# A change to a kernel

A Trainium2 kernel in raw Bass. Each change is traced through the code before it is run; then its result is given, and at the end why.

## The inputs

The reference program's inputs, by name, type and shape:

~~~text
x: float32 [16, 64, 256]
ctx_2048: float32 [16, 64, 256]
mask_BxS2_bk0: bool [16, 64]
g_xattn: float32 [2]
g_ffn: float32 [2]
L0_xattn_w: float32 [256]
L0_xattn_u: float32 [256]
L0_ffn_w_gate_up: float32 [2048, 256]
L0_ffn_w_proj: float32 [256, 1024]
L1_ffn_weight: float32 [256, 256]
L1_ffn_weight_scale: float32 []
L1_ffn_bias: float32 [256]
~~~

## The kernel

This version passes the check below. Parts that the changes do not touch are left out, as marked.

~~~python
from contextlib import ExitStack
import concourse.bass as bass
from concourse import mybir
from concourse.alu_op_type import AluOpType as ALU
ACT = mybir.ActivationFunctionType
AX_X = mybir.AxisListType.X
F32 = mybir.dt.float32
BF16 = mybir.dt.bfloat16
FP16 = mybir.dt.float16
U16 = mybir.dt.uint16
U32 = mybir.dt.uint32
U8 = mybir.dt.uint8
P = 128
LN_EPS = 1e-5
RMS_EPS = 2.0 ** -23
# ... lines 16 to 21 stand in the diff
BONUS_CAP = 60.0
FP8_MAX = 448.0
FP8_SCALE_MIN = 1e-7
FP8_LEAST_NORMAL = 2.0 ** -6
FP8_MAGIC = 1.5 * 2.0 ** 20
MASKED = 1e30
def gated_blocks(nc, x, ctx_in, mask, g_xattn, g_ffn, w_decay, u_bonus, w_gate_up, w_proj,
                 w_lin, w_lin_scale, b_lin, out):
    B, T, C = x.shape
    H = w_proj.shape[1]
    NTOK = B * T
    TILES = NTOK // P
    CHUNKS = 2
    TPC = TILES // CHUNKS
    CT = TPC * P
    BPC = B // CHUNKS
    CH = C // P
    HT = H // P
    RG = 4
    PAIRS = 6
    PARTS = [(0, TPC, 2), (TPC, 2, 7), (TPC + 2, 2, 6)]
    PART_UNITS = [(0, HT), (HT, HT // 2), (HT + HT // 2, HT // 2)]
    UNITS = 2 * HT
    XT_COUNT = (CH, CH + 1, CH + 2)
    XT_BANK = (3, 7)
    MIX_BANK = (2, 3, 4)
    MSQ_BANK = (2, 7, 4)
    GU_PAIRS = 4
    assert (C, T, H, CT) == (256, 64, 1024, 512)
    with ExitStack() as ctx:
        def sb(name, shape, dt=F32):
            return ctx.enter_context(nc.sbuf_tensor(name, shape, dt))
# ... lines 54 to 59 stand in the diff
        ctxT = sb("ctxT", [P, CH, NTOK])
        wgu_raw = sb("wgu_raw", [P, RG, 4, C])
        wp_raw = sb("wp_raw", [P, 2, H])
        wlin_raw = sb("wlin_raw", [P, 2, C])
        wT = sb("wT", [P, PAIRS, 1024], BF16)
        wabs = sb("wabs", [P, PAIRS, 1024], BF16)
        wscale = sb("wscale", [P, PAIRS, 1024], BF16)
        wmask = sb("wmask", [P, 2, 1024], BF16)
        wsign = sb("wsign", [P, 2, 1024], BF16)
        ident = sb("ident", [P, P])
        sign_bits = sb("sign_bits", [P, 1], U32)
        group_ones = sb("group_ones", [P, P], BF16)
        group_pick = sb("group_pick", [P, 2], BF16)
        ones_col = sb("ones_col", [P, 1])
        minus_half = sb("minus_half", [P, TPC])
        t_row = sb("t_row", [1, CT])
        wu_rows = sb("wu_rows", [2, C])
        ngrow = sb("ngrow", [1, C])
        b_row = sb("b_row", [1, C])
        bg_row = sb("bg_row", [1, C])
        bias_bc = sb("bias_bc", [P, C])
        g_row = sb("g_row", [1, 8])
        ones_row = sb("ones_row", [1, P])
        ones_row_b = sb("ones_row_b", [1, T], BF16)
        masked_bias = sb("masked_bias", [P, 1])
# ... lines 85 to 94 left out
        dec = sb("dec", [P, CH, BPC * (T + 1)])
        kv = sb("kv", [P, CHUNKS * CH, 2, BPC, T + 1])
        sums = sb("sums", [P, CHUNKS * CH, 2, BPC, T + 1])
# ... lines 98 to 115 left out
        mask_add = sb("mask_add", [P, TILES, T])
        valid = sb("valid", [P, TILES])
        sc = sb("sc", [P, TILES, T])
        scs = sb("scs", [P, TILES, T])
# ... lines 120 to 123 left out
        E = sb("E", [P, TILES, P])
        wls = sb("wls", [P, 1])
        wls_tg = sb("wls_tg", [P, 1])
        wl = sb("wl", [P, CH, C])
        wl_parts = sb("wl_parts", [P, 3, CH, C], BF16)
# ... lines 129 to 133 left out
        h0 = wgu_raw.rearrange("p g r c -> p (g r c)").rearrange("p (j t) -> p j t", j=HT)
        h1 = sums.rearrange("p k w b t -> p (k w b t)")[:, 0:HT * CT].rearrange("p (j t) -> p j t", j=HT)
        hidden = (h0, h1)
        wpf = wscale[:, 0:4, :].rearrange("p a b -> p (a b)").bitcast(F32).rearrange("p (a b) -> p a b", a=2)
        xqt = kv.rearrange("p k w b t -> p (k w b t)")[:, CH * NTOK:2 * CH * NTOK].rearrange("p (k t) -> p k t", k=4)
        qT = kv.rearrange("p k w b t -> p (k w b t)")[:, 0:CH * NTOK].rearrange("p (c n) -> p c n", c=CH)
        ET = wp_raw[:, 0, :]
        wl_res = wp_raw[:, 1, :].rearrange("p (a c o) -> p a c o", a=2, c=CH)
        xqe = wmask.rearrange("p b (k t) -> p (b k) t", k=2)
        xqm = wsign.rearrange("p b (k t) -> p (b k) t", k=2)
        squares = [sq[:, 0, :], sq[:, 1, :], y[:, 0, :], y[:, 1, :]]
        xn3T = den.rearrange("p (a b) t -> p a (b t)", a=CH)
        xq = wabs[:, 0:2, :]
        warm = sil[:, 1, :].bitcast(BF16)
# ... lines 148 to 155 stand in the diff
        warm_ready = sem("warm_ready")
        in_mask = sem("in_mask")
        in_bias = sem("in_bias")
        mask_row = sem("mask_row")
        mask_ps_ready = sem("mask_ps_ready")
        mask_ready = sem("mask_ready")
        cols_ps = sem("cols_ps")
        ident_0 = sem("ident_0")
        ident_ready = sem("ident_ready")
        const_ready = sem("const_ready")
        group_0 = sem("group_0")
        group_ready = sem("group_ready")
        edges_ready = sem("edges_ready")
        dec_0 = sem("dec_0")
# ... lines 170 to 175 left out
        vT_ready = sem("vT_ready")
        kT_ready = sem("kT_ready")
        ctxT_ready = sem("ctxT_ready")
        G_ready = sem("G_ready")
# ... lines 180 to 184 left out
        y_ready = sem("y_ready")
        yT_ready = sem("yT_ready")
        res_ready = [sem(f"res_ready{i}") for i in range(4)]
        mv_ready = [sem(f"mv_ready{i}") for i in range(4)]
        ve_ready = sem("ve_ready")
        rstd_ready = [sem(f"rstd_ready{i}") for i in range(4)]
        xn_ready = [sem(f"xn_ready{i}") for i in range(4)]
# ... lines 192 to 199 stand in the diff
        wq_ready = sem("wq_ready")
        aspread_ps = sem("aspread_ps")
        xnT_ps = sem("xnT_ps")
        xhi_ready = sem("xhi_ready")
        xlo_ready = sem("xlo_ready")
        gate_ps = sem("gate_ps")
        up_ps = sem("up_ps")
# ... lines 207 to 239 left out
        xq_ready = sem("xq_ready")
        lin_ps = sem("lin_ps")
        fin_ready = sem("fin_ready")
        finv_ready = sem("finv_ready")
        xqb_ready = sem("xqb_ready")
        xqt_ready = sem("xqt_ready")
        out_done = sem("out_done")
# ... lines 247 to 254 stand in the diff
        QUANT_ORDER = (0, 1, 4, 2, 3, 5)
        def gu_bank(n, up):
            return 4 + 2 * (n % 2) + up if n < HT else 4 + (2 * (n - HT) + up) % 3
        def part_of(n):
            return 0 if n < HT else 1 + (n - HT) // (HT // 2)
        def added(n):
            return n - HT - part_of(n) + 1
# ... lines 262 to 270 left out
            return by_half(xqm[:, k, :])
        def xq_block(k):
            return xq[:, :, 2 * k * P:2 * (k + 1) * P]
        block = ctx.enter_context(nc.Block())
        @block.sync
        def _(sp):
            for q in range(2):
# ... lines 278 to 289 stand in the diff
                sp.dma_start(out_t[:, 2 * k:2 * k + 2, :], res[:, 2 * k:2 * k + 2, :]).then_inc(out_done, 16)
            sp.wait_ge(out_done, 64)
        @block.gpsimd
        def _(pool):
            own = [0]
            def link(ins):
                own[0] += 1
                ins.then_inc(own_p, 1)
                pool.wait_ge(own_p, own[0])
            pool.memset(ident[:, :], 0.0).then_inc(ident_0, 1)
            pool.wait_ge(ident_0, 1)
            pool.affine_select(out=ident[:, :], in_=ident[:, :], compare_op=ALU.not_equal, fill=1.0, base=0,
                               pattern=[[-1, P]], channel_multiplier=1).then_inc(ident_ready, 1)
            pool.memset(minus_half[:, :], -0.5)
            pool.memset(masked_bias[:, :], -MASKED)
            pool.memset(ones_row[:, :], 1.0)
            pool.memset(ones_row_b[:, :], 1.0)
# ... lines 307 to 312 stand in the diff
            pool.memset(dec.rearrange("p c (b t) -> p c b t", t=T + 1)[:, :, :, 0:1], 0.0).then_inc(dec_0, 1)
            pool.memset(E[:, :, :], 0.0)
            def power_and_shift(stage, first, n, count):
                tiles = slice(first, first + n)
                pool.wait_ge(mv_ready[stage], count)
                link(pool.tensor_scalar(ve[:, stage, tiles], mv[:, stage, tiles, 1], LN_EPS, 1.0, ALU.add, ALU.mult))
                link(pool.tensor_tensor(rstd[:, stage, tiles], ve[:, stage, tiles], minus_half[:, 0:n], ALU.pow))
                link(pool.tensor_scalar(nmean[:, tiles], mv[:, stage, tiles, 0], -1.0, 0.0, ALU.mult, ALU.add))
                pool.tensor_tensor(shift[:, tiles], nmean[:, tiles], rstd[:, stage, tiles],
                                   ALU.mult).then_inc(rstd_ready[stage], 1)
            def power(stage, first, n, count):
                tiles = slice(first, first + n)
                pool.wait_ge(mv_ready[stage], count)
                link(pool.tensor_scalar(ve[:, stage, tiles], mv[:, stage, tiles, 1], LN_EPS, 1.0, ALU.add, ALU.mult))
                pool.tensor_tensor(rstd[:, stage, tiles], ve[:, stage, tiles], minus_half[:, 0:n],
                                   ALU.pow).then_inc(rstd_ready[stage], 1)
            def add_bias(k, q):
                pool.wait_ge(xn_ready[3], q + 1)
                pool.tensor_tensor(res[:, 2 * k:2 * k + 2, :], res[:, 2 * k:2 * k + 2, :],
                                   bias_bc[:, :].unsqueeze(1).broadcast_to([P, 2, C]), ALU.add).then_inc(resb_ready, 1)
            power(0, 0, TPC, 1)
            pool.wait_ge(dec_0, 2)
            pool.wait_ge(decay_exp, 1)
# ... lines 336 to 342 stand in the diff
            pool.wait_ge(in_bias, 16)
            pool.tensor_scalar(bg_row[:, :], b_row[:, :], tg[0:1, 3:4], 0.0, ALU.mult, ALU.add).then_inc(bias_ready, 1)
            def sum_squares(n):
                q = part_of(n)
                first = PART_UNITS[q][0]
                pool.wait_ge(sq_ready, n + 1)
                if n == first + 1:
# ... lines 350 to 357 left out
            def part_power(stage, q):
                power(stage, PARTS[q][0], PARTS[q][1], q + 1)
# ... lines 360 to 363 left out
            for n in (HT + 1, HT + 2, HT + 3):
# ... lines 365 to 367 left out
            sum_squares(HT + 5)
            part_power(3, 0)
            sum_squares(HT + 6)
# ... lines 371 to 380 left out
        def _(act):
# ... lines 382 to 390 left out
            act.activation(mb_row.rearrange("a i s m -> a (i s m)"), m_row.rearrange("a i s m -> a (i s m)"),
                           ACT.Copy).then_inc(mask_row, 1)
            act.wait_ge(cols_ps, 1)
            act.activation(wls[:, :], wls_col, ACT.Copy)
            act.activation(tg[:, :], gate_cols, ACT.Tanh).then_inc(tg_ready, 1)
            def front_value(h, c):
                act.wait_ge(vT_ready, CH * h + c + 1)
                act.activation(ctxT[:, c, h * CT:(h + 1) * CT], ps[:, 2 + c, :], ACT.Copy).then_inc(ctxT_ready, 1)
            def front_key(k):
                act.wait_ge(kT_ready, k + 1)
                act.activation(kv[:, k, 0, :, 1:T + 1], ps[:, k % CH, :].rearrange("p (b t) -> p b t", t=T),
                               ACT.Exp).then_inc(G_ready, 1)
            def invert(k):
                act.wait_ge(den_ready, k + 1)
                act.activation(den[:, k, :], den[:, k, :], ACT.Ln).then_inc(ln_den, 1)
                act.wait_ge(ln_den, k + 1)
                act.activation(den[:, k, :], den[:, k, :], ACT.Exp, scale=-1.0).then_inc(inv_ready, 1)
            def ln_apply(stage, first, n, count):
                act.wait_ge(rstd_ready[stage], count)
                for i in range(first, first + n):
# ... lines 411 to 422 stand in the diff
                if g < CH:
                    act.activation(xhi[:, 0, g, :], ps[:, 2 + g, :], ACT.Copy).then_inc(xhi_ready, 1)
                else:
                    o = (g - CH) * 2 * P
                    act.activation(xhi[:, 1, :, o:o + 2 * P], by_half(ps[:, XT_BANK[g - CH], :]), ACT.Copy).then_inc(xhi_ready, 1)
            def mask_in():
                act.wait_ge(const_ready, 1)
                act.wait_ge(mask_ps_ready, 1)
                act.activation(mask_add.rearrange("p i m -> p (i m)"), mask_ps, ACT.Identity, scale=MASKED,
                               bias=masked_bias[:, 0:1]).then_inc(mask_ready, 1)
            front_value(0, 0)
            act.wait_ge(cols_ready, 2)
            act.activation(exp_out[:, :], exp_in[:, :], ACT.Exp).then_inc(decay_exp, 1)
            act.wait_ge(edges_ready, 1)
            front_key(0)
            front_value(0, 1)
# ... lines 439 to 465 stand in the diff
                if n >= 2:
                    act.wait_ge(h_ready, n - 1)
                act.activation(sil[:, n % 2, :], ps[:, gu_bank(n, 0), :], ACT.Silu).then_inc(sil_ready, 1)
            def square(n):
                act.wait_ge(h_ready, n + 1)
                if 4 <= n < HT + 3:
                    act.wait_ge(sq_used, n - 3)
                elif n == HT + 3:
                    act.wait_ge(msq_ps, 1)
                elif n >= HT + 4:
                    act.wait_ge(sqsum_ready, added(HT + 3))
                act.activation(squares[n % 4], hidden[n // HT][:, n % HT, :], ACT.Square).then_inc(sq_ready, 1)
            def project_weight(a):
                act.wait_ge(wq_ready, QUANT_ORDER.index(GU_PAIRS + a) + 1)
                act.activation(wpf[:, a, :], wT[:, GU_PAIRS + a, :], ACT.Copy).then_inc(wpf_ready, 1)
            def linear_weight():
                act.wait_ge(wlT_ps, 1)
                act.wait_ge(wls_ready, 1)
                act.activation(wl[:, :, :].rearrange("p c o -> p (c o)"), ps[:, 3, :], ACT.Copy, scale=wls_tg[:, 0:1])
                act.activation(wl_parts[:, 0, :, :].rearrange("p c o -> p (c o)"), ps[:, 3, :], ACT.Copy,
                               scale=wls_tg[:, 0:1]).then_inc(wl_f, 1)
            def bias_spread():
                act.wait_ge(bias_ps, 1)
                act.activation(bias_bc[:, :], ps[:, 0, 0:C], ACT.Copy).then_inc(bias_in, 1)
            def linear_middle():
                act.wait_ge(wl_rest, 1)
                act.activation(wl_parts[:, 1, :, :], wl_res[:, 0, :, :], ACT.Copy).then_inc(wl_mid, 1)
            def q_in(q):
                first, n, bank = PARTS[q]
                if q == 0:
                    for c in range(CH):
                        act.wait_ge(qT_ps, c + 1)
                        act.activation(qT[:, c, cols_of(q)], ps[:, bank + c, :], ACT.Copy).then_inc(qT_ready, 1)
                else:
                    act.wait_ge(qT_ps, XT_COUNT[q])
                    act.activation(qT[:, :, cols_of(q)], by_half(ps[:, bank, :]), ACT.Copy).then_inc(qT_ready, 1)
            def softmax_exp(q):
                act.wait_ge(scs_ready, q + 1)
                for s in range(2):
                    r = slice(64 * s, 64 * s + 64)
                    act.activation(E[r, tiles_of(q), 64 * s:64 * s + 64], scs[r, tiles_of(q), :], ACT.Exp).then_inc(E_ready, 1)
            def attn_in(q):
                first, n, bank = PARTS[q]
                act.wait_ge(ET_ps, q + 1)
                act.activation(ET[:, cols_of(q)], ps[:, bank + (q == 0), 0:n * P], ACT.Copy).then_inc(ET_ready, 1)
            def xn3_in(q):
                first, n, bank = PARTS[q]
                if q == 0:
                    for c in range(CH):
                        act.wait_ge(xn3T_ps, c + 1)
                        act.activation(xn3T[:, c, cols_of(q)], ps[:, bank + c, :], ACT.Copy).then_inc(xn3T_ready, 1)
                else:
                    act.wait_ge(xn3T_ps, XT_COUNT[q])
                    act.activation(xn3T[:, :, cols_of(q)], by_half(ps[:, bank, :]), ACT.Copy).then_inc(xn3T_ready, 1)
            for n in range(UNITS):
# ... lines 521 to 523 left out
                if n >= 1 and n not in (HT, HT + 4):
# ... lines 525 to 530 left out
                if n in (3, 5):
                    act.preload_act_table_set("natural_log_exp_and_others")
                    invert(2 + n // 5)
# ... lines 534 to 538 left out
                if n == HT + 3:
# ... lines 540 to 544 left out
                if n == HT + 4:
                    attn_in(0)
                    linear_middle()
                if n == HT + 5:
# ... lines 549 to 561 left out
            for k in range(4):
                act.activation(by_half(xqe[:, k, :]), xn3T[:, :, 2 * k * P:2 * (k + 1) * P], ACT.Copy,
                               scale=finv[:, 0:1]).then_inc(xqb_ready, 1)
            for k in range(4):
                act.wait_ge(lin_ps, k + 1)
                act.activation(res[:, 2 * k:2 * k + 2, :].rearrange("p i c -> p (i c)"), ps[:, k, :], ACT.Copy).then_inc(fin_ready, 1)
        @block.tensor
        def _(pe):
            def spread_rows():
                pe.wait_ge(in_w, 16)
                pe.wait_ge(in_rows, 64)
                for c in range(CH):
                    pe.matmul(ps[:, 6, 2 * c:2 * c + 2], wu_rows[0:2, c * P:(c + 1) * P], ident[0:2, 0:2], start=True, stop=True)
                pe.matmul(ps[:, 1, 4:9], ones_row[0:1, :], g_row[0:1, 0:5], start=True, stop=True).then_inc(cols_ps, 1)
            def spread_mask():
                pe.wait_ge(mask_row, 1)
                for half in range(2):
                    mm = pe.matmul(ps[64 * half:64 * half + 64, 7, :], ones_row_b[0:1, :], mb_row[0:1, :, half, :],
                                   start=True, stop=True)
                mm.then_inc(mask_ps_ready, 1)
            def front_values(h):
                pe.wait_ge(in_ctx[h], 16)
                for c in range(CH):
                    if h > 0:
                        pe.wait_ge(ctxT_ready, CH * (h - 1) + c + 1)
                    for i in range(TPC):
                        t = pe.transpose(ps[:, 2 + c, i * P:(i + 1) * P],
                                         ctx_sb[:, h * TPC + i, c * P:(c + 1) * P], ident[:, :])
                    t.then_inc(vT_ready, 1)
            def decay_row(h, c):
                if h == 0:
                    if c == 0:
                        pe.wait_ge(const_ready, 1)
                        pe.wait_ge(guard_row, 1)
                    if c == 1:
                        pe.wait_ge(tg_ready, 1)
                else:
                    pe.wait_ge(G_ready, CH * (h - 1) + c + 1)
# ... lines 600 to 636 stand in the diff
                pe.wait_ge(amax_ready, 1)
                pe.transpose(ps[:, 4, 0:P], amax1[:, :].broadcast_to([P, P]), ident[:, :]).then_inc(aspread_ps, 1)
            def y_back(h):
                bank = 2 + h
                pe.wait_ge(y_ready, CH * (h + 1))
                if h == 0:
                    pe.wait_ge(ctxT_ready, CHUNKS * CH)
                else:
                    pe.wait_ge(wl_f, 1)
                    pe.wait_ge(sil_ready, HT - 1)
                for i in range(TPC):
                    for c in range(CH):
                        o = (i % 2) * C + c * P
                        t = pe.transpose(ps[:, bank + i // 2, o:o + P], y[:, CH * h + c, i * P:(i + 1) * P], ident[:, :])
                    if i % 2:
# ... lines 652 to 658 stand in the diff
                    t.then_inc(xnT_ps, 1)
            def second_half_xT(g):
                pe.wait_ge(res_ready[1], 2 + g)
                pe.wait_ge(xn_ready[1], 1 + g)
                if g == 0:
                    pe.wait_ge(wl_f, 1)
                else:
                    pe.wait_ge(h_ready, HT)
                for c in range(CH):
                    for i in range(2):
                        o = c * 2 * P + i * P
                        t = pe.transpose(ps[:, XT_BANK[g], o:o + P], xn[:, TPC + 2 * g + i, c * P:(c + 1) * P], ident[:, :])
                t.then_inc(xnT_ps, 1)
            def part_T(stage, q, ready):
                first, n, bank = PARTS[q]
                if stage == 2:
                    pe.wait_ge(xn_ready[2], q + 1)
# ... lines 676 to 682 left out
                else:
                    pe.wait_ge(res_ready[3], q + 1)
                    if q == 0:
                        pe.wait_ge(xn_ready[3], 1)
                    else:
                        pe.wait_ge(xn_ready[3], q + 1)
                for c in range(CH):
                    for i in range(n):
                        b, o = (bank + c, i * P) if q == 0 else (bank, c * 2 * P + i * P)
                        t = pe.transpose(ps[:, b, o:o + P], xn[:, first + i, c * P:(c + 1) * P], ident[:, :])
                    if q == 0 or c == CH - 1:
                        t.then_inc(ready, 1)
            def gate_up(n):
                j = n % HT
                if n < HT:
# ... lines 698 to 700 left out
                if n == 1:
                    pe.wait_ge(wsc_raw, PAIRS)
                if n >= HT and n == PART_UNITS[part_of(n)][0]:
                    pe.wait_ge(xlo_ready, CH + part_of(n))
                for up in range(2):
                    bank = gu_bank(n, up)
                    if n >= HT:
# ... lines 708 to 716 left out
                    if n < HT:
                        blocks = [(j, 0, slice(0, CT), 0)]
                    else:
                        o = (part_of(n) - 1) * 2 * P
                        m = 2 * ((n - HT) % (HT // 2))
                        blocks = [(m, 0, slice(o, o + 2 * P), 1), (m + 1, 2 * P, slice(o, o + 2 * P), 1)]
                    for jj, d, cols, h in blocks:
                        p = 2 * (jj // 4) + up
                        out = ps[:, bank, d:d + cols.stop - cols.start]
                        for c in range(CH):
                            w = wT[:, p, c * 512 + (jj % 4) * P:c * 512 + (jj % 4 + 1) * P]
                            pe.matmul(out, w, xhi[:, h, c, cols], start=(c == 0), stop=False)
                            mm = pe.matmul(out, w, xlo[:, h, c, cols], start=False, stop=(c == CH - 1))
                    mm.then_inc(up_ps if up else gate_ps, 1)
            def project(n, halves=(0, 1)):
                q, j = part_of(n), n % HT
                if n == 0:
                    pe.wait_ge(bias_in, 1)
                if n == HT:
                    pe.wait_ge(res_ready[2], 1)
                pe.wait_ge(h_ready, n + 1)
                if q == 0:
                    pe.wait_ge(wpf_ready, 1 + j // 4)
                    for i in range(TPC):
                        o = (i % 2) * C
                        mm = pe.matmul(ps[:, i // 2, o:o + C], h0[:, j, i * P:(i + 1) * P],
                                       wpf[:, j // 4, (j % 4) * C:(j % 4 + 1) * C],
                                       start=(j == 0 and i % 2 == 0), stop=(j == HT - 1), skip_group_check=True)
                else:
                    m = 2 * ((n - HT) % (HT // 2))
                    for e in halves:
                        for i in range(2):
                            o = e * 2 * P + i * P
                            mm = pe.matmul(ps[:, q - 1, i * C:(i + 1) * C], h1[:, j, o:o + P],
                                           wpf[:, (m + e) // 4, ((m + e) % 4) * C:((m + e) % 4 + 1) * C],
                                           start=(m + e == 0 and i == 0), stop=(m + e == HT - 1), skip_group_check=True)
                if n + 1 == sum(PART_UNITS[q]) and halves[-1] == 1:
                    mm.then_inc(proj_ps, 1)
            def unit_squares(n):
                pe.wait_ge(sq_ready, n + 1)
                if n == 0:
                    pe.wait_ge(xlo_ready, CH)
                for i in range(TPC):
                    mm = pe.matmul(ps[:, MSQ_BANK[0], i:i + 1], squares[n % 4][:, i * P:(i + 1) * P], ones_col[:, :],
                                   start=(n == 0 and i == 0), stop=(n == HT - 1), skip_group_check=True)
                if n == HT - 1:
                    mm.then_inc(msq_ps, 1)
                else:
                    mm.then_inc(sq_used, 1)
            def square_sums(q, src, first, last):
                bank = MSQ_BANK[q]
                for i in range(2):
                    for o in (i * P, 2 * P + i * P):
                        mm = pe.matmul(ps[:, bank, i:i + 1], src[:, o:o + P], ones_col[:, :],
                                       start=(first and i == 0 and o == 0), stop=last, skip_group_check=True)
                if last:
                    mm.then_inc(msq_ps, 1)
            def sums_second():
                pe.wait_ge(sqsum_ready, added(HT + 3))
# ... lines 776 to 782 left out
            def scores(q):
                first, n, bank = PARTS[q]
                pe.wait_ge(qT_ready, XT_COUNT[q])
                for i in range(n):
                    for s in range(2):
                        r = (first + i) * P + 64 * s
                        for c in range(CH):
                            mm = pe.matmul(ps[64 * s:64 * s + 64, bank, i * T:(i + 1) * T],
                                           qT[:, c, r:r + 64], ctxT[:, c, r:r + 64],
                                           start=(c == 0), stop=(c == CH - 1))
                mm.then_inc(sc_ps, 1)
            def probs_back(q):
                first, n, bank = PARTS[q]
# ... lines 796 to 798 left out
                for i in range(n):
                    t = pe.transpose(ps[:, bank + (q == 0), i * P:(i + 1) * P], E[:, first + i, :], ident[:, :])
                t.then_inc(ET_ps, 1)
            def attend(q):
                first, n, bank = PARTS[q]
                pe.wait_ge(sc_read, q + 1)
                pe.wait_ge(ET_ready, q + 1)
                for i in range(n):
                    o = (i % 2) * C
                    mm = pe.matmul(ps[:, bank + i // 2, o:o + C], ET[:, (first + i) * P:(first + i + 1) * P],
                                   ctx_sb[:, first + i, :], start=True, stop=True)
                mm.then_inc(att_ps, 1)
            def linear_weight():
                pe.wait_ge(in_wlin, 16)
                for c in range(CH):
                    for o in range(2):
                        t = pe.transpose(ps[:, 3, c * C + o * P:c * C + (o + 1) * P],
                                         wlin_raw[:, o, c * P:(c + 1) * P], ident[:, :])
                t.then_inc(wlT_ps, 1)
            def bias_back():
                pe.wait_ge(bias_ready, 1)
                pe.wait_ge(G_ready, CHUNKS * CH)
                pe.matmul(ps[:, 0, 0:C], ones_row[0:1, :], bg_row[0:1, :], start=True, stop=True).then_inc(bias_ps, 1)
            def residual_back(k):
                pe.wait_ge(resb_ready, k + 1)
                pe.matmul(ps[:, k, :], ident[:, :], res[:, 2 * k:2 * k + 2, :].rearrange("p i c -> p (i c)"),
                          start=True, stop=False, skip_group_check=True)
            def dummies(n, bank):
                for _ in range(n):
                    pe.matmul(ps[:, bank, :], warm[:, 0:P], warm[:, 0:512], start=True, stop=True)
            def keep_warm(n, bank, data):
                for _ in range(n):
                    pe.matmul(ps[:, bank, :], group_ones[:, :], data[:, 0, 0:512], start=True, stop=True)
            pe.wait_ge(warm_ready, 1)
            dummies(WARM_FIRST, 7)
# ... lines 834 to 865 stand in the diff
            linear_weight()
            bias_back()
            gate_up(2)
            gate_up(3)
            project(0)
            unit_squares(0)
            project(1)
# ... lines 873 to 918 left out
            keep_warm(1, 5, wT)
# ... lines 920 to 922 left out
            keep_warm(4, 5, wT)
            part_T(2, 2, qT_ps)
            keep_warm(2, 5, wT)
# ... lines 926 to 928 left out
            keep_warm(2, 5, wT)
            probs_back(2)
            keep_warm(1, 5, wT)
# ... lines 932 to 934 left out
            keep_warm(8, 5, wT)
# ... lines 936 to 940 left out
            keep_warm(WARM_LAST, 5, wT)
            pe.wait_ge(wl_ready, 1)
            for k in range(4):
                pe.wait_ge(xq_ready, k + 1)
                for i in range(2):
                    n = 2 * k + i
                    for c in range(CH):
                        for part in range(3):
                            mm = pe.matmul(ps[:, k, i * C:(i + 1) * C], xq[:, c, n * P:(n + 1) * P],
                                           wl_parts[:, part, c, :], start=False, stop=(c == CH - 1 and part == 2),
                                           skip_group_check=True)
                mm.then_inc(lin_ps, 1)
                if 0 < k < 3:
                    keep_warm(WARM_BETWEEN, 5, wT)
        @block.vector
        def _(dve):
# ... lines 957 to 963 left out
            def ln_stats(stage, first, n):
                last = None
                for i in range(first, first + n):
                    if stage == 0 and i % 2 == 0 and i <= TPC:
# ... lines 968 to 975 left out
            def ln_apply(stage, first, n, count):
                dve.wait_ge(mv_ready[stage], count)
                dve.wait_ge(rstd_ready[stage], count)
                for i in range(first, first + n):
                    ins = dve.tensor_scalar(xn[:, i, :], res[:, i, :], mv[:, stage, i, 0:1], rstd[:, stage, i:i + 1],
                                            ALU.subtract, ALU.mult)
                ins.then_inc(xn_ready[stage], 1)
            def wkv(k):
                h, c = k // CH, k % CH
                v = ctxT[:, c, h * CT:(h + 1) * CT].rearrange("p (b t) -> p b t", t=T)
                def scan(w):
                    return dve.tensor_tensor_scan(sums[:, k, w, :, :].rearrange("p b t -> p (b t)"), dec[:, c, :],
                                                  kv[:, k, w, :, :].rearrange("p b t -> p (b t)"), 0.0, ALU.mult, ALU.add)
                def bonus_added(w):
                    return dve.scalar_tensor_tensor(out=ratio[:, w, k, :].rearrange("p (b t) -> p b t", t=T),
                                                    in0=kv[:, k, w, :, 1:T + 1], scalar=gain[:, c:c + 1],
                                                    in1=sums[:, k, w, :, 0:T], op0=ALU.mult, op1=ALU.add)
                dve.wait_ge(G_ready, k + 1)
# ... lines 994 to 997 left out
                gv = step(dve.tensor_tensor(kv[:, k, 1, :, 1:T + 1], kv[:, k, 0, :, 1:T + 1], v, ALU.mult))
# ... lines 999 to 1008 left out
            def residual(stage, first, n, bank, coef, count):
                for i in range(n):
                    o = (i % 2) * C
                    ins = dve.scalar_tensor_tensor(out=res[:, first + i, :], in0=ps[:, bank + i // 2, o:o + C],
                                                   scalar=coef(first + i), in1=res[:, first + i, :],
                                                   op0=ALU.mult, op1=ALU.add)
                ins.then_inc(res_ready[stage], 1)
                dve.wait_ge(res_ready[stage], count)
            def mix_out(q):
                dve.wait_ge(tg_ready, 1)
# ... lines 1019 to 1025 stand in the diff
                p, b = QUANT_ORDER[n], n % 2
                dve.wait_ge(wsc_raw, p + 1)
                after(step(dve.tensor_scalar(wscale[:, p, :], wscale[:, p, :], SCALE_MIN, None, ALU.max)))
                if n >= 2:
                    dve.wait_ge(wq_ready, n - 1)
                after(step(dve.tensor_tensor(wmask[:, b, :], wscale[:, p, :], wabs[:, p, :], ALU.subtract)))
                dve.tensor_tensor(wsign[:, b, :], wmask[:, b, :], wabs[:, p, :], ALU.is_lt)
                after(step(dve.tensor_tensor(wmask[:, b, :], wabs[:, p, :], wmask[:, b, :], ALU.add)))
                after(step(dve.tensor_tensor(wmask[:, b, :], wmask[:, b, :], wsign[:, b, :], ALU.mult)))
                dve.scalar_tensor_tensor(out=wT[:, p, :].bitcast(U32), in0=wT[:, p, :].bitcast(U32), scalar=sign_bits[:, 0:1],
# ... lines 1036 to 1045 left out
            def ffn_mul(n):
                dve.wait_ge(sil_ready, n + 1)
                dve.wait_ge(up_ps, n + 1)
                dve.tensor_tensor(hidden[n // HT][:, n % HT, :], ps[:, gu_bank(n, 1), :], sil[:, n % 2, :],
                                  ALU.mult).then_inc(h_ready, 1)
            def mean_square(q):
                dve.wait_ge(msq_ps, q + 1)
                dve.tensor_scalar(msq[:, tiles_of(q)], ps[:, MSQ_BANK[q], 0:PARTS[q][1]], 1.0 / H, RMS_EPS, ALU.mult,
# ... lines 1054 to 1060 left out
            def softmax_in(q):
                first, n, bank = PARTS[q]
                tiles = tiles_of(q)
                dve.wait_ge(sc_ps, q + 1)
                dve.scalar_tensor_tensor(out=sc[:, tiles, :], in0=ps[:, bank, 0:n * T].rearrange("p (i m) -> p i m", m=T),
                                         scalar=float(C) ** -0.5, in1=mask_add[:, tiles, :],
# ... lines 1067 to 1069 left out
                dve.tensor_tensor(scs[:, tiles, :], sc[:, tiles, :],
                                  smax[:, tiles].unsqueeze(2).broadcast_to([P, n, T]),
                                  ALU.subtract).then_inc(scs_ready, 1)
            def softmax_out(q):
                tiles = tiles_of(q)
                dve.wait_ge(E_ready, 2 * (q + 1))
                after(step(dve.tensor_reduce(ssum[:, tiles], E[:, tiles, :], AX_X, ALU.add)))
# ... lines 1077 to 1079 left out
            def attn_out(q):
                first, n, bank = PARTS[q]
                dve.wait_ge(att_ps, q + 1)
                residual(3, first, n, bank, lambda i: scoef[:, i:i + 1], q + 1)
# ... lines 1084 to 1092 left out
            def part_apply(stage, q):
                ln_apply(stage, PARTS[q][0], PARTS[q][1], q + 1)
            def greatest(q):
                first, n, _ = PARTS[q]
                dve.wait_ge(xn_ready[3], q + 1)
# ... lines 1098 to 1101 left out
            dve.memset(group_ones[:, :], 0.0)
            dve.memset(group_pick[:, :], 0.0).then_inc(group_0, 1)
            dve.wait_ge(group_0, 1)
            for s in range(2):
                dve.memset(group_ones[64 * s:64 * s + 64, 64 * s:64 * s + 64], 1.0)
# ... lines 1107 to 1110 left out
            ln_stats(0, 0, TPC)
            ln_apply(0, 0, TPC, 1)
            dve.wait_ge(cols_ps, 1)
            n1 = step(dve.tensor_scalar(guard[:, :], wcol, 0.0, None, ALU.max))
            dve.tensor_scalar(exp_in[:, 0:CH], wcol, 0.0, None, ALU.min).then_inc(cols_ready, 1)
            after(n1)
            after(step(dve.tensor_tensor(bonus[:, :], ucol, guard[:, :], ALU.add)))
            dve.tensor_scalar(exp_in[:, CH:2 * CH], bonus[:, :], BONUS_CAP, -BONUS_CAP, ALU.min,
                              ALU.max).then_inc(cols_ready, 1)
# ... lines 1120 to 1136 stand in the diff
            xn_low(1)
            quant(2)
            for n in range(UNITS):
                ffn_mul(n)
                if n == 1:
                    wkv(2)
                if n == 3:
# ... lines 1144 to 1236 left out
def kernel(**inputs):
# ... lines 1238 to 1243 left out
    for name in _INS:
# ... lines 1245 to 1248 left out
        args.append(nc.dram_tensor(f"in_{name}_dram", a.shape, _mybir.dt.from_np(a.dtype), kind="ExternalInput").ap())
    for i, (shape, dtype) in enumerate(_OUTS):
        dt = _mybir.dt.from_np(_np.dtype(dtype))
        args.append(nc.dram_tensor(f"out_{i}_dram", shape, dt, kind="ExternalOutput").ap())
# ... lines 1253 to 1256 left out
~~~

## The check

Each version is built for the chip and then run in the instruction-level simulator with its race detector on. The run must end, and the outputs must be finite and agree with the reference within bounds. A version can fail by a data race, a semaphore race, a deadlock, NaN or inf, wrong values, a read of memory that it has not written, or a refusal by the build. The simulator fills memory that was never written with NaN and refuses most reads of bytes that still belong to an earlier tile.

## Change 1, to the kernel above

~~~diff
--- before.py
+++ after.py
@@ -16,6 +16,8 @@
 GROUP = 64
 SCALE_MIN = 1e-8
 WARM_FIRST = 9
+WARM_SECOND = 4
+WARM_THIRD = 8
 WARM_FFN = 8
 WARM_LAST = 6
 WARM_BETWEEN = 3
@@ -54,6 +56,8 @@
         def sem(name):
             return ctx.enter_context(nc.semaphore(name))
         ps = ctx.enter_context(nc.psum_tensor("ps", [P, 8, 512], F32))
+        wgu_b = nc.dram_tensor("wgu_b", (2 * H, C), BF16)
+        wp_b = nc.dram_tensor("wp_b", (C, H), BF16)
         xs = sb("xs", [P, TILES, C])
         ctx_sb = sb("ctx_sb", [P, TILES, C])
         xn = sb("xn", [P, TILES, C])
@@ -148,8 +152,9 @@
         res = xs
         in_x = [sem(f"in_x{i}") for i in range(3)]
         in_ctx = [sem("in_ctx0"), sem("in_ctx1")]
-        in_wgu = [sem(f"in_wgu{i}") for i in range(RG)]
-        in_wp = sem("in_wp")
+        wgu_cast = [sem(f"wgu_cast{i}") for i in range(RG)]
+        wp_cast = sem("wp_cast")
+        in_wT = [sem(f"in_wT{i}") for i in range(PAIRS)]
         in_wlin = sem("in_wlin")
         in_w = sem("in_w")
         in_rows = sem("in_rows")
@@ -192,8 +197,6 @@
         xn_ready_act = sem("xn_ready_act")
         own_v = sem("own_v")
         own_p = sem("own_p")
-        wT_ps = sem("wT_ps")
-        wT_ready = sem("wT_ready")
         wabs_ready = sem("wabs_ready")
         wsum_ps = sem("wsum_ps")
         wsc_raw = sem("wsc_raw")
@@ -247,8 +250,8 @@
         x_t = x.rearrange("b t c -> (b t) c").rearrange("(i p) c -> p i c", p=P)
         ctx_t = ctx_in.rearrange("b t c -> (b t) c").rearrange("(i p) c -> p i c", p=P)
         out_t = out.rearrange("b t c -> (b t) c").rearrange("(i p) c -> p i c", p=P)
-        wgu_t = w_gate_up.rearrange("(g r p) c -> g p r c", g=RG, p=P)
-        wp_t = w_proj.rearrange("(d p) h -> p d h", p=P)
+        wgu_rows = w_gate_up.rearrange("(g r) c -> g r c", g=RG)
+        wgu_b_rows = wgu_b.rearrange("(g r) c -> g r c", g=RG)
         wlin_t = w_lin.rearrange("(o p) i -> p o i", p=P)
         mask_t = mask.rearrange("(a i two) m -> a i two m", a=1, two=2)
         ROW_GROUPS = [0, 2, 1, 3]
@@ -278,12 +281,17 @@
                 sp.dma_start(xs[:, 2 * q:2 * q + 2, :], x_t[:, 2 * q:2 * q + 2, :]).then_inc(in_x[q], 16)
             sp.dma_start(ctx_sb[:, 0:TPC, :], ctx_t[:, 0:TPC, :]).then_inc(in_ctx[0], 16)
             sp.dma_start(xs[:, TPC:TILES, :], x_t[:, TPC:TILES, :]).then_inc(in_x[2], 16)
-            g = ROW_GROUPS[0]
-            sp.dma_start(wgu_raw[:, g, :, :], wgu_t[g]).then_inc(in_wgu[g], 16)
             sp.dma_start(ctx_sb[:, TPC:TILES, :], ctx_t[:, TPC:TILES, :]).then_inc(in_ctx[1], 16)
-            for g in ROW_GROUPS[1:]:
-                sp.dma_start(wgu_raw[:, g, :, :], wgu_t[g]).then_inc(in_wgu[g], 16)
-            sp.dma_start(wp_raw[:, :, :], wp_t).then_inc(in_wp, 16)
+            for p in range(GU_PAIRS):
+                g = ROW_GROUPS[p]
+                sp.wait_ge(wgu_cast[g], 16)
+                for a in range(CH):
+                    sp.dma_start(wT[:, p, a * 512:(a + 1) * 512], wgu_b[g * 512:(g + 1) * 512, a * P:(a + 1) * P],
+                                 transpose=True).then_inc(in_wT[p], 16)
+            sp.wait_ge(wp_cast, 16)
+            for ht in range(HT):
+                p, o = GU_PAIRS + ht // 4, (ht % 4) * C
+                sp.dma_start(wT[:, p, o:o + C], wp_b[:, ht * P:(ht + 1) * P], transpose=True).then_inc(in_wT[p], 16)
             sp.dma_start(wlin_raw[:, :, :], wlin_t).then_inc(in_wlin, 16)
             for k in range(4):
                 sp.wait_ge(fin_ready, k + 1)
@@ -307,6 +315,10 @@
             pool.iota(t_row[:, :], pattern=[[0, BPC], [1, T]], base=0, channel_multiplier=0,
                       allow_small_or_imprecise_dtypes=True)
             pool.memset(ones_col[:, :], 1.0).then_inc(const_ready, 1)
+            for p in range(GU_PAIRS):
+                g = ROW_GROUPS[p]
+                pool.dma_start(wgu_b_rows[g], wgu_rows[g]).then_inc(wgu_cast[g], 16)
+            pool.dma_start(wp_b[:, :], w_proj).then_inc(wp_cast, 16)
             pool.memset(kv.rearrange("p k w b t -> p (k w b) t")[:, :, 0:1], 0.0).then_inc(edges_ready, 1)
             pool.memset(dec[:, :, :], 1.0).then_inc(dec_0, 1)
             pool.wait_ge(dec_0, 1)
@@ -336,7 +348,7 @@
             for c in range(CH):
                 pool.tensor_scalar(dec[:, c, :], dec[:, c, :], decay[:, c:c + 1], 0.0, ALU.mult,
                                    ALU.add).then_inc(dec_ready, 1)
-            power(0, TPC, TPC, 2)
+            power_and_shift(0, TPC, TPC, 2)
             power_and_shift(1, 0, TPC, 1)
             pool.wait_ge(tg_ready, 1)
             pool.tensor_tensor(wls_tg[:, :], wls[:, :], tg[:, 3:4], ALU.mult).then_inc(wls_ready, 1)
@@ -411,12 +423,10 @@
                     ins = act.activation(xn[:, i, :], res[:, i, :], ACT.Identity, scale=rstd[:, stage, i:i + 1],
                                          bias=shift[:, i:i + 1])
                 ins.then_inc(xn_ready_act, 1)
-            def weights_in(p):
-                act.wait_ge(wT_ps, p + 1)
-                act.activation(wT[:, p, :], ps[:, 4:6, :].rearrange("p a b -> p (a b)"), ACT.Copy).then_inc(wT_ready, 1)
             def scales_in(p):
                 act.wait_ge(wsum_ps, p + 1)
-                act.activation(wscale[:, p, :], ps[:, 6:8, :].rearrange("p a b -> p (a b)"), ACT.Copy,
+                bank = 4 + 2 * (p % 2)
+                act.activation(wscale[:, p, :], ps[:, bank:bank + 2, :].rearrange("p a b -> p (a b)"), ACT.Copy,
                                scale=1.0 / GROUP).then_inc(wsc_raw, 1)
             def xn_high(g):
                 act.wait_ge(xnT_ps, g + 1)
@@ -439,27 +449,22 @@
             front_key(1)
             act.preload_act_table_set("natural_log_exp_and_others")
             mask_in()
-            weights_in(0)
             invert(0)
-            weights_in(1)
-            scales_in(0)
-            invert(1)
             front_value(1, 0)
             front_value(1, 1)
-            weights_in(2)
+            scales_in(0)
             scales_in(1)
-            weights_in(3)
+            invert(1)
+            ln_apply(0, TPC, TPC, 2)
+            front_key(CH)
             scales_in(2)
-            front_key(CH)
             front_key(CH + 1)
             act.preload_act_table_set("silu_and_others")
-            weights_in(4)
             ln_apply(1, 0, TPC, 1)
             scales_in(3)
+            scales_in(4)
             xn_high(0)
             xn_high(1)
-            weights_in(5)
-            scales_in(4)
             scales_in(5)
             def silu(n):
                 act.wait_ge(gate_ps, n + 1)
@@ -600,37 +605,24 @@
                 pe.matmul(ps[:, c, :], ngrow[0:1, c * P:(c + 1) * P], t_row[0:1, :],
                           start=True, stop=False, skip_group_check=True)
             def front_keys(h, c):
-                pe.wait_ge(xn_ready[0], h + 1)
+                if h == 0:
+                    pe.wait_ge(xn_ready[0], 1)
+                else:
+                    pe.wait_ge(xn_ready_act, 1)
                 for i in range(TPC):
                     mm = pe.matmul(ps[:, c, i * P:(i + 1) * P], xn[:, h * TPC + i, c * P:(c + 1) * P], ident[:, :],
                                    start=False, stop=(i == TPC - 1), skip_group_check=True)
                 mm.then_inc(kT_ready, 1)
-            def weight_transposes(p):
-                if p < GU_PAIRS:
-                    g = ROW_GROUPS[p]
-                    pe.wait_ge(in_wgu[g], 16)
-                else:
-                    pe.wait_ge(in_wp, 16)
-                if p > 0:
-                    pe.wait_ge(wT_ready, p)
-                for a in range(2):
-                    for i in range(4):
-                        if p < GU_PAIRS:
-                            src = wgu_raw[:, g, i, a * P:(a + 1) * P]
-                        else:
-                            ht = 4 * (p - GU_PAIRS) + 2 * a + i // 2
-                            src = wp_raw[:, i % 2, ht * P:(ht + 1) * P]
-                        t = pe.transpose(ps[:, 4 + a, i * P:(i + 1) * P], src, ident[:, :])
-                t.then_inc(wT_ps, 1)
             def weight_sums(p):
                 pe.wait_ge(wabs_ready, p + 1)
-                if p == 0:
+                bank = 4 + 2 * (p % 2)
+                if p == 1:
                     pe.wait_ge(mask_ready, 1)
                     pe.wait_ge(cols_ready, 2)
-                else:
-                    pe.wait_ge(wsc_raw, p)
+                if p >= 2:
+                    pe.wait_ge(wsc_raw, p - 1)
                 for a in range(2):
-                    mm = pe.matmul(ps[:, 6 + a, :], group_ones[:, :], wabs[:, p, a * 512:(a + 1) * 512],
+                    mm = pe.matmul(ps[:, bank + a, :], group_ones[:, :], wabs[:, p, a * 512:(a + 1) * 512],
                                    start=True, stop=True)
                 mm.then_inc(wsum_ps, 1)
             def spread_greatest():
@@ -652,7 +644,7 @@
                         t.then_inc(yT_ready, 1)
             def first_half_xT():
                 pe.wait_ge(res_ready[1], 1)
-                pe.wait_ge(xn_ready_act, 1)
+                pe.wait_ge(xn_ready_act, 2)
                 for c in range(CH):
                     for i in range(TPC):
                         t = pe.transpose(ps[:, 2 + c, i * P:(i + 1) * P], xn[:, i, c * P:(c + 1) * P], ident[:, :])
@@ -834,32 +826,28 @@
             pe.wait_ge(ident_ready, 1)
             decay_row(0, 0)
             spread_rows()
+            dummies(WARM_SECOND, 7)
             front_values(0)
             front_keys(0, 0)
             decay_row(0, 1)
             front_keys(0, 1)
             spread_mask()
+            front_values(1)
             pe.wait_ge(group_ready, 1)
-            weight_transposes(0)
-            front_values(1)
-            weight_transposes(1)
             weight_sums(0)
-            weight_transposes(2)
             weight_sums(1)
-            weight_transposes(3)
+            dummies(WARM_THIRD, 2)
             y_back(0)
             decay_row(1, 0)
             front_keys(1, 0)
             decay_row(1, 1)
             front_keys(1, 1)
             weight_sums(2)
-            weight_transposes(4)
+            weight_sums(3)
+            weight_sums(4)
             pe.wait_ge(G_ready, CHUNKS * CH)
             dummies(WARM_FFN, 1)
             first_half_xT()
-            weight_sums(3)
-            weight_transposes(5)
-            weight_sums(4)
             weight_sums(5)
             gate_up(0)
             gate_up(1)
@@ -1019,7 +1007,7 @@
                 dve.wait_ge(yT_ready, 2 + q)
                 residual(1, PARTS[q][0], PARTS[q][1], MIX_BANK[q], lambda i: tg[:, 0:1], q + 1)
             def weights_abs(p):
-                dve.wait_ge(wT_ready, p + 1)
+                dve.wait_ge(in_wT[p], 32 if p < GU_PAIRS else 64)
                 dve.tensor_scalar(wabs[:, p, :].bitcast(U16), wT[:, p, :].bitcast(U16), 0x7FFF, None,
                                   ALU.bitwise_and).then_inc(wabs_ready, 1)
             def quant(n):
@@ -1120,17 +1108,16 @@
             wkv(0)
             ln_stats(0, TPC, TPC)
             weights_abs(0)
+            weights_abs(1)
             wkv(1)
             wkv_out(0)
             wkv_out(1)
-            weights_abs(1)
-            ln_apply(0, TPC, TPC, 2)
+            weights_abs(2)
+            weights_abs(3)
+            weights_abs(4)
             mix_out(0)
             ln_stats(1, 0, TPC)
-            weights_abs(2)
-            weights_abs(3)
             quant(0)
-            weights_abs(4)
             weights_abs(5)
             quant(1)
             xn_low(0)
~~~

### Trace

1. The diff in order.
- Constants `WARM_SECOND = 4` and `WARM_THIRD = 8` are added.
- DRAM tensors `wgu_b` (2048 x 256) and `wp_b` (256 x 1024) are added in BF16.
- Semaphores: `in_wgu`, `in_wp`, `wT_ps` and `wT_ready` go; `wgu_cast[4]`, `wp_cast` and `in_wT[6]` come.
- SP: fp32 weight loads become transposing loads into `wT`.
- Pool: five casting DMAs are added; `power(0, TPC, TPC, 2)` becomes `power_and_shift`.
- ACT: `weights_in` goes, `scales_in` alternates banks 4-5 and 6-7, the order changes, and `ln_apply(0, TPC, TPC, 2)` arrives.
- PE: `weight_transposes` goes, `weight_sums` alternates banks, `xn_ready_act` is waited at 1 and 2, and dummies go into banks 7 and 2.
- DVE: `weights_abs` waits on `in_wT`, the order changes, and `ln_apply(0, TPC, ...)` leaves.

2. Are the casts legal? They are fp32 to BF16, issued on `pool`. The Trainium skill's DMA page ties casting to GpSimd and plain transposes to SP/ACT, and both hold here. The transposes take 2-byte elements, write SBUF, and all come from SP, so there is one stream. Each source is [512, 128] or [256, 128], each destination [128, 512] or [128, 256]. Legal as printed.

3. Does DRAM get written before it is read? `sp.wait_ge(wgu_cast[g], 16)` waits for the full count of the only DMA on that semaphore, and `wp_cast` likewise. For `p` 0, g=0, rows 0..511; for `p` 1, g=2, rows 1024..1535; for `p` 3, g=3. Closed by those waits.

4. Does `wT` keep its layout? `gate_up` reads `c * 512 + (jj % 4) * P`. The DMA puts row r, column a*128+c at `wT[c, p, a*512+r]`, which agrees. For the projection, ht=0 goes to p=4, o=0; ht=5 to p=5, o=256; ht=7 to p=5, o=768. The removed code put ht = 4*(p-4)+2a+i//2 at a*512+i*128, with the C half in i%2, the same places. Layout kept.

5. Can the `in_wT` waits pass early? Pairs 0..3 get two DMAs, total 32, and the wait is 32. Pairs 4 and 5 get four, total 64, and the wait is 64. Every wait is for the full total, so intermediate counts do not matter.

6. Are banks 4..7 ordered for `weight_sums`? p=0 writes 4-5, with no earlier printed use there. p=1 writes 6-7: the column values in bank 6 are covered by `cols_ready` 2, the mask in bank 7 by `mask_ready`. p=2 waits `wsc_raw` 1, p=4 waits 3, p=5 waits 4; each count proves the previous user of that bank pair was read. `gate_up(1)` waits `PAIRS`. `gate_up(0)` writes 4-5 after `scales_in(4)`, which precedes `xn_high(0)` on ACT's FIFO; the wait on the x parts lies in lines left out. Nothing wrong is visible.

7. `dummies(WARM_SECOND, 7)` comes before `spread_mask`, which writes bank 7 later on the same in-order PE queue, and no engine reads the dummies. This is harmless.

8. What of `dummies(WARM_THIRD, 2)`? `dummies` holds no wait and writes all of `ps[:, 2, :]`, start=True. The previous user of bank 2 is `front_values(1)`: c=0 transposes four tiles into `ps[:, 2, ...]` and increments `vT_ready` to 3. ACT reads it in `front_value(1, 0)`: `ps[:, 2 + c, :]`, c=0, into `ctxT[:, 0, 512:1024]`, incrementing `ctxT_ready` to 3. So which wait on PE lies between that transpose and the dummies?

9. PE's list after `front_values(1)`: `group_ready` 1 (early constants); `weight_sums(0)`: `wabs_ready` 1; `weight_sums(1)`: `wabs_ready` 2, `mask_ready` 1, `cols_ready` 2; then the dummies. `front_values(1)` itself waits `ctxT_ready` 1 and 2, which are the first half's reads. The wait for all four, `pe.wait_ge(ctxT_ready, CHUNKS * CH)`, is in `y_back(0)`, after the dummies.

10. Can one of those waits carry the order indirectly? On ACT the order is `mask_in()`, `invert(0)`, `front_value(1, 0)`, `front_value(1, 1)`, `scales_in(0)`. `mask_ready` is raised two steps before the read, so it proves nothing about it. `wabs_ready` 2 comes from DVE: `wkv(0)`, `ln_stats(0, TPC, TPC)`, `weights_abs(0)`, `weights_abs(1)`. `weights_abs` waits only on `in_wT`, raised by SP DMAs that depend on Pool casts. Pool issues those after its constants, with no printed wait on ACT's second-half read. `wkv(0)` is chunk 0, needing `G_ready` 1 and the first half of `ctxT`; a few of its lines are left out, but it feeds `den_ready` to `invert(0)`, which precedes `front_value(1, 0)`. `wkv_out(0)` comes after `weights_abs(1)`. `wsc_raw`, which would prove ACT had passed the read, is no longer waited for at p=1 (`if p >= 2`).

11. Therefore the PE write of bank 2 and ACT's read of bank 2 are unordered. The PSUM page says a TensorE write and a ScalarE read in one bank and quadrant at once collide, and the engines have no mutual order without a semaphore. If the dummies land first, `ctxT` second half receives products of `warm`. In time, the weight DMAs probably make the dummies late, so values may come out right; that does not order the accesses.

12. Remaining places. `dummies(WARM_FFN, 1)` is preceded by `G_ready` 4. `xn` tiles 4..7 on ACT: `rstd_ready[0]` 2 follows `power_and_shift`, which writes `shift`; then `front_keys(1, c)` waits `xn_ready_act` 1, and `first_half_xT` waits 2, matching ACT's two calls.

13. Deadlock? ACT's `scales_in(1)` needs `weight_sums(1)`, which precedes `y_back(0)`. `invert(1)` needs `wkv(1)`, reached after `weights_abs(1)`. `y_back(0)` needs `wkv_out(1)`, reached after `invert(1)`. `scales_in(2)` needs `weight_sums(2)`, after `front_keys(1, 1)`, whose `xn_ready_act` 1 is earlier on ACT. `weight_sums(4)` waits `wsc_raw` 3, given by `scales_in(2)`. No cycle shows.

14. Weighing: the build shows no refusal, layout and counts agree, and no cycle appears. The one fault is the unguarded `dummies(WARM_THIRD, 2)` against `front_value(1, 0)`. A detector that judges by order should report it on any schedule. The forecast is a data race on PSUM bank 2.

Verdict before the run: it fails with a data race (chance of passing: 14 in 100).

### Result

The version failed with a data race.

~~~text
PsumBankConflict: PSUM bank conflict (core 0): PE WRITE(ps) and the earlier Activation READ(ps) both use PSUM bank 2, partitions 0-31, and nothing orders them: the earlier instruction is Activation instruction #19 and engine PE is only synchronized with Activation instructions through #16.
Prior Instruction I-234 : ACT Activation wait:S[vT_ready]>=3 out=[dt.float32@ctxT_set+512:[[2048, 128], [1, 512]]] in=[dt.float32@ps_set+1024:[[4096, 128], [1, 512]], 0, 1, 0] func=ActivationFunctionType.Copy  update:S[ctxT_ready]++1
Current Instruction I-507 :  PE Matmult out=[dt.float32@ps_set+1024:[[4096, 128], [1, 512]]] in=[dt.bfloat16@sil_set+1024:[[2048, 128], [1, 512]], dt.bfloat16@sil_set+1024:[[2048, 128], [1, 128]]] start_tensor_calc=True stop_tensor_calc=True tile_size=(128, 128) tile_position=(0, 0) 
~~~

## Trying a fix

Steps 8 to 11 found this. Activation #19, I-234, is `front_value(1, 0)` reading bank 2 into `ctxT_set+512`; I-507 is a `dummies(WARM_THIRD, 2)` matmul, with PE synchronized only through #16. A `ctxT_ready` wait for `CH + 1` before the dummies supplies the order.

~~~diff
--- before.py
+++ after.py
@@ -837,4 +837,5 @@
             weight_sums(0)
             weight_sums(1)
+            pe.wait_ge(ctxT_ready, CH + 1)
             dummies(WARM_THIRD, 2)
             y_back(0)
~~~

Count 3 of `ctxT_ready` is raised by the read of bank 2 itself. The new wait cannot close a cycle: `front_value(1, 0)` needs `front_values(1)`, `spread_mask` and `wkv(0)`, whose printed inputs all precede the wait. Bank 3 is untouched until `y_back(0)`, which waits for 4. The other dummies have no open reader. The risk left is a second fault in the new weight path or the moved `ln_apply`, partly behind left-out lines. Chance of passing: 84 in 100.

The patched version passed the check.

The patched version passed, so the reported pair is ordered and no second fault showed in the simulator; it was not run on a chip. The patch cures the fault: `ctxT_ready` 3 is raised by the read of bank 2 itself. It gives up the dummies' freedom to start before that read. The printed code shows no other place to mend. The forecast's remark on left-out lines named a risk, not the cause.

## Why change 1 failed

The deciding rule is the PSUM page's: two engines on one bank and quadrant need a semaphore, since the chip raises an error and readers get wrong data. Before the change `y_back(0)` was the next PE writer of bank 2, and its wait for all of `ctxT_ready` protected the read. On hardware the read could return wrong data where the two overlap; even without overlap, early dummies would overwrite the values. Whether the timing allows this is not run.

The trace in hindsight. The forecast was right. Steps 8 to 11 decided it: they named the bank, the PE write, the ACT read and the missing wait, and the message names that same pair. The patched version, with only that wait added, passed.

Step 6 rested partly on left-out lines for `gate_up(0)`, and step 10 on left-out lines of `wkv`; the message settles the latter. The guess in step 11 that the weight DMAs make the dummies late is not run. The trace named no second fault, and the patched version showed none.

To carry over. When warm-up matmuls are added into a PSUM bank, find every access of that bank by another engine that must come first, and check that PE waits before them for something ordered after it, such as the access itself, a later compute instruction or an explicit drain of the same in-order engine, or an instruction of a further engine that itself waited for the access. A count raised by an earlier instruction proves nothing about it.
